# A change to a kernel

A Trainium2 kernel in Tile. Each change is traced through the code before it is run; then its result is given, and at the end why.

## The inputs

From the reference program:

~~~python
kernel_name = 'mk_macaron_d1_jaxref_r8_2745a8'
_drawn_inputs = setup_inputs
def setup_inputs(seed: int=0):
    np.random.seed(seed)
    _w = jnp.asarray
    def _L0_attn_setup():
        import jax, jax.numpy as jnp
        import numpy as np
        import math
        HIDDEN = 256
        NUM_HEADS = 16
        HEAD_SIZE = HIDDEN // NUM_HEADS
        BATCH = 2
        SEQ = 256
        key = jax.random.key(seed)
        k_x, k_wq, k_bq, k_wo, k_bo = jax.random.split(key, 5)
        scale_in = 1.0 / math.sqrt(HIDDEN)
        return {'x': jax.random.normal(k_x, (BATCH, SEQ, HIDDEN), dtype=jnp.float32), 'Wqkv': jax.random.normal(k_wq, (HIDDEN, 3 * HIDDEN), dtype=jnp.float32) * scale_in, 'bqkv': jax.random.normal(k_bq, (3 * HIDDEN,), dtype=jnp.float32) * 0.01, 'Wo': jax.random.normal(k_wo, (HIDDEN, HIDDEN), dtype=jnp.float32) * scale_in, 'bo': jax.random.normal(k_bo, (HIDDEN,), dtype=jnp.float32) * 0.01}
    _L0_attn_in = _L0_attn_setup()
    def _L0_ffn_setup():
        import jax, jax.numpy as jnp
        import numpy as np
        HIDDEN = 256
        N_EXPERTS = 8
        N_SHARED = 2
        TOP_K = 2
        MOE_FF = 176
        SHARED_FF = N_SHARED * MOE_FF
        SCALE = 2.5
        BATCH, SEQ = (2, 128)
        key = jax.random.key(seed)
        ks = jax.random.split(key, 8)
        s = 0.02
        return {'hidden_states': jax.random.normal(ks[0], (BATCH, SEQ, HIDDEN), jnp.float32), 'gate_w': jax.random.normal(ks[1], (N_EXPERTS, HIDDEN), jnp.float32) * s, 'shared_wg': jax.random.normal(ks[2], (SHARED_FF, HIDDEN), jnp.float32) * s, 'shared_wu': jax.random.normal(ks[3], (SHARED_FF, HIDDEN), jnp.float32) * s, 'shared_wd': jax.random.normal(ks[4], (HIDDEN, SHARED_FF), jnp.float32) * s, 'exp_wg': jax.random.normal(ks[5], (N_EXPERTS, MOE_FF, HIDDEN), jnp.float32) * s, 'exp_wu': jax.random.normal(ks[6], (N_EXPERTS, MOE_FF, HIDDEN), jnp.float32) * s, 'exp_wd': jax.random.normal(ks[7], (N_EXPERTS, HIDDEN, MOE_FF), jnp.float32) * s}
    _L0_ffn_in = _L0_ffn_setup()
    _d = {'L0_attn_x': _L0_attn_in['x'], 'L0_attn_Wqkv': _L0_attn_in['Wqkv'], 'L0_attn_bqkv': _L0_attn_in['bqkv'], 'L0_attn_Wo': _L0_attn_in['Wo'], 'L0_attn_bo': _L0_attn_in['bo'], 'L0_ffn_gate_w': _L0_ffn_in['gate_w'], 'L0_ffn_shared_wg': _L0_ffn_in['shared_wg'], 'L0_ffn_shared_wu': _L0_ffn_in['shared_wu'], 'L0_ffn_shared_wd': _L0_ffn_in['shared_wd'], 'L0_ffn_exp_wg': _L0_ffn_in['exp_wg'], 'L0_ffn_exp_wu': _L0_ffn_in['exp_wu'], 'L0_ffn_exp_wd': _L0_ffn_in['exp_wd']}
    _x0 = _d['L0_attn_x']
    _d['L0_attn_x'] = jax.random.normal(jax.random.fold_in(jax.random.key(seed), 1), (4, 512, 256), dtype=_x0.dtype)
    del _x0
    return _d
def setup_inputs(seed=0):
    import zlib
    import numpy as np
    out = dict(_drawn_inputs(seed))
    spreads = {}
    factors = {'L0_attn_bqkv': 4.878,
     'L0_attn_bo': 5.872,
     'L0_ffn_gate_w': 8.569,
     'L0_ffn_shared_wg': 2.893,
     'L0_ffn_shared_wu': 2.862,
     'L0_ffn_shared_wd': 2.857,
     'L0_ffn_exp_wg': 2.721,
     'L0_ffn_exp_wu': 2.692,
     'L0_ffn_exp_wd': 2.679}
    for name, (base, spread) in spreads.items():
        noise = np.random.default_rng([zlib.crc32(name.encode()), seed]).standard_normal(out[name].shape)
        drawn = base * np.exp(spread * noise) if base else spread * noise
        out[name] = jnp.asarray(drawn.astype(out[name].dtype))
    for name, factor in factors.items():
        out[name] = (out[name] * factor).astype(out[name].dtype)
    return out
~~~

## The kernel

This version passes the check below. Parts that the changes do not touch are left out, as marked.

~~~python
from contextlib import ExitStack
import concourse.bass as bass
import concourse.tile as tile
from concourse import mybir
from concourse.masks import make_causal_mask, make_identity, make_lower_triangular
from concourse._compat import with_exitstack
F32 = mybir.dt.float32
I32 = mybir.dt.int32
U32 = mybir.dt.uint32
PE = mybir.EngineType.PE
SP = mybir.EngineType.SP
AF = mybir.ActivationFunctionType
ALU = mybir.AluOpType
AX = mybir.AxisListType
PSUM = bass.MemoryType.PSUM
DRAM = bass.MemoryType.DRAM
P = 128
B = 4
S = 512
D = 256
NT = S // P
KD = D // P
H = 16
HD = 16
NG = 4
NH = 2
E = 8
FE = 176
FS = 352
NC = 3
G2 = 2 * FE
FH = FE // 2
T = B * S
W = D + 16
ROWS = T + P
PADROW = E * ROWS
GROUPS = [range(B), range(B - 1), range(B - 1, B)]
FIRST, MOST, LAST = range(3)
NBS = [len(bs) * S * 2 // P + E - 1 for bs in GROUPS]
NB = max(NBS)
EPS = 1e-5
SCALE = 2.5
MASKED = -10000.0
DROP = -1e30
BIG = 3e38
def rows_of(c):
    return min(P, FS - c * P)
@with_exitstack
def macaron(ctx: ExitStack, tc: tile.TileContext, x_in, wqkv_in, bqkv_in, wo_in, bo_in, gate_in,
            swg_in, swu_in, swd_in, egu_in, ewd_in, out):
    nc = tc.nc
    const = ctx.enter_context(tc.tile_pool(name="const", bufs=1))
    work = ctx.enter_context(tc.tile_pool(name="work", bufs=2))
# ... lines 54 to 65 stand in the diff
    gw = const.tile([P, KD, E], F32, name="gw")
    wsg = const.tile([P, KD, FS], F32, name="wsg")
    wsu = const.tile([P, KD, FS], F32, name="wsu")
    wsd = const.tile([P, NC, D], F32, name="wsd")
    wgu = const.tile([P, KD, E * G2], F32, name="wgu")
    wd = const.tile([FH, 2, E * D], F32, name="wd")
    wqkv = const.tile([P, KD, 3 * D], F32, name="wqkv")
    wo = const.tile([P, KD, D], F32, name="wo")
    bv = const.tile([P, D], F32, name="bv")
    bo = const.tile([P, D], F32, name="bo")
    bqk = const.tile([P, 2, NH], F32, name="bqk")
    load_x(0, nc.sync)
    load_x(1, nc.scalar)
    nc.sync.dma_start(out=gw, in_=gate_in.rearrange("(k p) e -> p k e", p=P))
    nc.scalar.dma_start(out=wsg, in_=swg_in.rearrange("(k p) f -> p k f", p=P))
    nc.sync.dma_start(out=wsu, in_=swu_in.rearrange("(k p) f -> p k f", p=P))
# ... lines 82 to 85 left out
    for lo in (0, E * G2 // 2):
        hi = lo + E * G2 // 2
        nc.sync.dma_start(out=wgu[:, :, lo:hi], in_=egu_in[:, lo:hi].rearrange("(k p) f -> p k f", p=P))
    nc.sync.dma_start(out=wd, in_=ewd_in.rearrange("(c p) n -> p c n", p=FH))
    nc.sync.dma_start(out=wqkv, in_=wqkv_in.rearrange("(k p) n -> p k n", p=P))
    nc.sync.dma_start(out=wo, in_=wo_in.rearrange("(k p) n -> p k n", p=P))
    nc.sync.dma_start(out=bv, in_=bqkv_in[2 * D:3 * D].partition_broadcast(P))
    nc.sync.dma_start(out=bo, in_=bo_in.partition_broadcast(P))
    with nc.allow_non_contiguous_dma(reason="512 biases, once"):
        nc.sync.dma_start(out=bqk, in_=bqkv_in[0:2 * D].rearrange("(s h p) -> p s h", s=2, h=NH))
# ... lines 96 to 102 left out
    triangle = const.tile([P, S], F32, name="triangle")
    nc.gpsimd.memset(triangle, 0.0)
    make_causal_mask(nc, triangle[:, S - P:S], mask_val=DROP)
# ... lines 106 to 111 left out
    nc.gpsimd.affine_select(
        out=nfloor, in_=nfloor, compare_op=ALU.not_equal, fill=BIG,
        base=-(S - 1), pattern=[[P, NT]], channel_multiplier=1,
# ... lines 115 to 120 left out
    token = numbers(const, "token", [[P, B * NT]], channel=1)
# ... lines 122 to 127 left out
    nc.gpsimd.iota(blank[:, D:D + 1], pattern=[[0, 1]], base=T, channel_multiplier=1,
                   allow_small_or_imprecise_dtypes=True)
    nc.gpsimd.memset(blank[:, D + 1:D + 2], -1.0)
# ... lines 131 to 134 left out
    for g in range(len(GROUPS)):
        dispatched[g] = dram.tile([PADROW + P, W], F32, name=f"dispatched{g}")
        returned[g] = dram.tile([2 * T, D], F32, name=f"returned{g}")
    va = const.tile([P, NT, H, 32], F32, name="va")
    spread = [const.tile([P, NT, 4, 32], F32, name=f"spread{v}") for v in range(2)]
    own = const.tile([P, 2], F32, name="own")
    extra = const.tile([P, 2], F32, name="extra")
    qscale = const.tile([P, 2], F32, name="qscale")
    qbias = const.tile([P, 2, NH], F32, name="qbias")
    kbias = const.tile([P, 2, NH], F32, name="kbias")
    def blanks():
        nc.gpsimd.memset(va, 0.0)
        nc.gpsimd.memset(va[:, :, :, 0:1], 1.0)
        for v in range(2):
            nc.gpsimd.memset(spread[v], 0.0)
    def constants():
        blocks = ident.rearrange("p (r c) -> p r c", c=32)
        for v in range(2):
            nc.vector.tensor_reduce(own[:, v:v + 1], blocks[:, :, 16 * v:16 * v + 16], AX.XY, ALU.add)
            at0 = 16 * (1 - v)
            nc.vector.tensor_reduce(extra[:, v:v + 1], blocks[:, :, at0:at0 + 1], AX.XY, ALU.add)
        nc.vector.tensor_scalar(qscale, extra, -0.25, 0.25, ALU.mult, ALU.add)
        for v in range(2):
            nc.vector.tensor_scalar(qbias[:, v], bqk[:, 0], qscale[:, v:v + 1], None, ALU.mult)
            nc.vector.tensor_scalar(
                kbias[:, v], bqk[:, 1], own[:, v:v + 1], extra[:, v:v + 1], ALU.mult, ALU.add
            )
    stats, roots, shifts, normed = {}, {}, {}, {}
    def measure(b, tiles=range(NT)):
        if tiles[0] == 0:
            stats[b] = work.tile([P, NT, 2], F32, tag="mv", name="mv", bufs=4)
        for t in tiles:
            st = work.tile([P, 6], F32, tag="st", name="st", bufs=4)
            nc.vector.bn_stats(st, xs[b][:, t, :])
            nc.vector.bn_aggr(stats[b][:, t, :], st)
    def root(b):
        rs = work.tile([P, NT], F32, tag="rs", name="rs", bufs=4)
        nc.gpsimd.tensor_scalar(rs, stats[b][:, :, 1], EPS, None, ALU.add)
        nc.gpsimd.tensor_tensor(rs, rs, power, ALU.pow)
        roots[b] = rs
    def offset(b):
        shift = work.tile([P, NT], F32, tag="nmr", name="nmr", bufs=4)
        nc.vector.scalar_tensor_tensor(shift, stats[b][:, :, 0], -1.0, roots[b], ALU.mult, ALU.mult)
        shifts[b] = shift
    def scale(b, tiles=range(NT), pool=None):
        if tiles[0] == 0:
            normed[b] = (pool or work).tile([P, NT, W], F32, tag="xn", name="xn", bufs=4 if pool else 2)
        for t in tiles:
            nc.scalar.activation(
                normed[b][:, t, 0:D], xs[b][:, t, :], AF.Identity,
                bias=shifts[b][:, t:t + 1], scale=roots[b][:, t:t + 1],
            )
    def transposed(src, k, dst):
        pt = dense("pt")
        for t in range(NT):
            nc.tensor.transpose(pt[:, t * P:(t + 1) * P], src[:, t, k * P:(k + 1) * P], ident)
        nc.scalar.copy(dst[:, k, :], pt)
# ... lines 192 to 195 left out
    def apart(group, members, ins):
        tc.declare_no_dep(ins, group=group, reason="distinct rows")
        tc.add_to_no_dep_group(group, ins)
        members.append(ins)
    def tick():
        nc.gpsimd.memset(ticked, 0.0)
    def after(ins, others):
        for o in others:
            tc.add_manual_dep(ins, o.name, SYNC, reason="rows written through indices")
# ... lines 205 to 208 left out
    def logits(b, half):
        if half == 0:
            tops[b] = {"pl": dense("pl")[:, 0:NT * E].rearrange("p (t e) -> p t e", e=E)}
        pl = tops[b]["pl"]
        for t in (2 * half, 2 * half + 1):
            for k in range(KD):
                nc.tensor.matmul(
                    pl[:, t, :], lhsT=rowsT[b][:, k, t * P:(t + 1) * P], rhs=gw[:, k, :],
                    start=(k == 0), stop=(k == KD - 1),
                )
    def sigmoid(b, i):
        r = tops[b]
        if i == 0:
            r["sc"] = small("r_sc")
            nc.vector.tensor_scalar(r["sc"], r["pl"], -80.0, None, ALU.max)
            nc.scalar.activation(r["sc"], r["sc"], AF.Exp, scale=-1.0)
        else:
            nc.vector.tensor_scalar(r["sc"], r["sc"], 1.0, None, ALU.add)
            nc.vector.reciprocal(r["sc"], r["sc"])
    def top(b, n):
        r = tops[b]
        if n == 0:
            r["best"] = small("r_best", (P, 2, NT))
            r["hot"] = small("r_hot", (P, 2, NT, E))
            src = r["sc"]
        else:
            src = small("r_rest")
            nc.vector.scalar_tensor_tensor(src, r["hot"][:, 0], -4.0, r["sc"], ALU.mult, ALU.add)
# ... lines 237 to 240 left out
        nc.vector.tensor_tensor(eq, eq, desc, ALU.mult)
# ... lines 242 to 244 left out
    def count(group, b):
        r = tops[b]
        r["both"] = small("r_both")
        nc.vector.tensor_tensor(r["both"], r["hot"][:, 0], r["hot"][:, 1], ALU.add)
# ... lines 249 to 253 left out
        for t in range(NT):
            n = (b - bs[0]) * NT + t
            nc.vector.tensor_tensor(cum[:, n + 1], cum[:, n], r["both"][:, t], ALU.add)
    def label(b):
        xn = normed[b]
        nc.gpsimd.memset(xn[:, :, D + 2:W], 0.0)
        nc.gpsimd.tensor_copy(xn[:, :, D], token[:, NT * b:NT * (b + 1)])
        nc.gpsimd.tensor_copy(xn[:, :, D + 1], tops[b][0])
    def rank(group, b):
# ... lines 263 to 265 left out
        pp = dense("pp")[:, 0:NT * E]
# ... lines 267 to 270 left out
        nc.vector.tensor_tensor(row, pp.rearrange("p (t e) -> p t e", e=E), first_row, ALU.add)
        sel = small("r_sel", (P, 2, NT, E))
        nc.vector.tensor_tensor(sel, r["hot"], row.unsqueeze(1).to_broadcast([P, 2, NT, E]), ALU.mult)
        dest = small("r_dest", (P, 2, NT))
        nc.vector.tensor_reduce(dest, sel, AX.X, ALU.add)
        at = r["at"] = work.tile([P, 2, NT], U32, tag="r_at", name="r_at")
        nc.vector.tensor_copy(at, dest)
    def gate(group, b):
        best = tops[b]["best"]
        den = small("r_den", (P, NT))
        nc.vector.scalar_tensor_tensor(den, best[:, 0], 1e-20, best[:, 1], ALU.add, ALU.add)
        rec = small("r_rec", (P, NT))
        nc.vector.reciprocal(rec, den)
        g = work.tile([P, 2, NT], F32, tag="gate", name="gate", bufs=B + 1)
        nc.vector.scalar_tensor_tensor(
            g, best, 0.5 * SCALE, rec.unsqueeze(1).to_broadcast([P, 2, NT]), ALU.mult, ALU.mult
        )
        gates[group, b] = g
    def send(group, b, i):
        t, n = i // 2, i % 2
        at = tops[b]["at"]
        tick()
        apart(f"moved{group}", moves[group], nc.gpsimd.indirect_dma_start(
            out=dispatched[group][:], out_offset=bass.IndirectOffsetOnAxis(ap=at[:, n, t:t + 1], axis=0),
            in_=normed[b][:, t, :], in_offset=None,
        ).ins)
    def value(ap, engine, top):
        return nc.values_load(
            ap, engines=[engine], min_val=0, max_val=top,
            skip_runtime_bounds_check_because="the table is made from counts that add up to the tokens",
        )
    tables = {}
    def plan(group, pool=None):
        nb, tiles = NBS[group], len(GROUPS[group]) * NT
        spare, used = None if pool else work.tile([P, S], F32, tag="h", name="spare", bufs=NC + 1), [0]
        def small(name, shape, dt=F32, keep=False):
            if pool or keep:
                return (pool or work).tile(list(shape), dt, tag=f"p_{name}{group}", name=f"p_{name}", bufs=1)
# ... lines 309 to 312 left out
        total = dense("total")[:, 0:E]
# ... lines 314 to 318 left out
        nc.vector.tensor_tensor(pads, total, first_row[:, 0], ALU.add)
        for e in range(E):
            r = value(pads[0:1, e:e + 1], SP, PADROW - P)
            apart(f"moved{group}", moves[group], nc.sync.dma_start(
                out=dispatched[group][bass.ds(r, P), :], in_=blank
# ... lines 324 to 330 left out
        nc.vector.tensor_reduce(need, more, AX.X, ALU.add)
        end = small("end", (P, E))
        nc.vector.tensor_tensor_scan(end, ones[:, 0:E], need, 0.0, ALU.mult, ALU.add)
# ... lines 334 to 337 left out
        nc.vector.tensor_reduce(ex, past, AX.X, ALU.add)
        nc.vector.tensor_tensor(past, past, ends, ALU.mult)
# ... lines 340 to 342 left out
        nc.vector.scalar_tensor_tensor(row, st, -float(P), block_row[:, 0:nb], ALU.mult, ALU.add)
        nc.vector.scalar_tensor_tensor(row, ex, float(ROWS), row, ALU.mult, ALU.add)
        rows_i = small("rows", (P, nb), I32, True)
        nc.vector.tensor_scalar(rows_i, row, float(PADROW), None, ALU.min)
        gu_i = small("gu", (P, nb), I32, True)
        nc.vector.tensor_scalar(gu_i, ex, E - 1.0, float(G2), ALU.min, ALU.mult)
        d_i = small("d", (P, nb), I32, True)
        nc.vector.tensor_scalar(d_i, ex, E - 1.0, float(D), ALU.min, ALU.mult)
        number = small("number", (P, nb), keep=True)
        nc.vector.tensor_scalar(number, ex, -1.0, float(E), ALU.mult, ALU.add)
        tables[group] = rows_i, gu_i, d_i, number
    def experts(fp, groups, beside):
        pairs = [(g, list(range(j, min(j + 2, NBS[g])))) for g in groups for j in range(0, NBS[g], 2)]
        xbs, ids, xTs, hbs, hTs = {}, {}, {}, {}, {}
        def load(p):
            g, js = pairs[p]
            xb = fp.tile([P, 2, W], F32, tag="xb", name="xb", bufs=5)
            for i, j in enumerate(js):
                r = value(tables[g][0][0:1, j:j + 1], SP, PADROW)
                ins = nc.sync.dma_start(out=xb[:, i], in_=dispatched[g][bass.ds(r, P), :]).ins
                after(ins, moves[g])
            xbs[p] = xb
# ... lines 365 to 371 stand in the diff
            xT = fp.tile([P, 2, KD, P], F32, tag="xT", name="xT", bufs=2)
            nc.scalar.copy(xT[:, 0:n], pt[:, 0:n])
            xTs[p] = xT
            second = fp.tile([P, 2], F32, tag="second", name="second", bufs=3)
            nc.vector.tensor_tensor(
                second[:, 0:n], xb[:, 0:n, D + 1], tables[g][3][:, j:j + n], ALU.not_equal
            )
            to = fp.tile([P, 2], U32, tag="to", name="to", bufs=6)
            nc.vector.scalar_tensor_tensor(
                to[:, 0:n], second[:, 0:n], float(T), xb[:, 0:n, D], ALU.mult, ALU.add
            )
            ids[p] = to
# ... lines 384 to 401 stand in the diff
            pt = dense("ht")[0:FH].rearrange("p (i c q) -> p i c q", i=2, c=2)
            for i in range(n):
                for c in range(2):
                    nc.tensor.transpose(pt[:, i, c], hb[:, i, c * FH:(c + 1) * FH], ident)
            hT = fp.tile([FH, 2, 2, P], F32, tag="hT", name="hT", bufs=2)
            nc.vector.tensor_copy(hT[:, 0:n], pt[:, 0:n])
            hTs[p] = hT
# ... lines 409 to 415 stand in the diff
                    nc.tensor.matmul(
                        py[:, i], lhsT=hT[:, i, c], rhs=wd[:, c, bass.ds(o, D)],
                        start=(c == 0), stop=(c == 1),
                    )
            y = fp.tile([P, 2, D], F32, tag="yb", name="yb", bufs=3)
            nc.scalar.copy(y[:, 0:n], py[:, 0:n])
            for i in range(n):
                tick()
                apart(f"back{g}", backs[g], nc.gpsimd.indirect_dma_start(
                    out=returned[g][:], out_offset=bass.IndirectOffsetOnAxis(ap=to[:, i:i + 1], axis=0),
                    in_=y[:, i], in_offset=None, bounds_check=2 * T - 1, oob_is_err=False,
                ).ins)
# ... lines 428 to 431 left out
        for s in range(N + 3):
# ... lines 433 to 437 left out
            for f, *args in beside.get(s, ()):
                f(*args)
    fetched = {}
    def fetch(group, b, pool=None, both=False):
        ys = fetched[group, b] = (pool or work).tile(
            [P, 2, NT, D], F32, tag="ys", name="ys", bufs=B if pool else 1
        )
        for q in range(NT // 2):
            for n in range(2):
                lo = n * T + b * S + 2 * q * P
# ... lines 448 to 452 left out
    def merge(group, b, t):
        for n in range(2):
            nc.vector.scalar_tensor_tensor(
                xs[b][:, t], fetched[group, b][:, n, t], gates[group, b][:, n, t:t + 1], xs[b][:, t],
                ALU.mult, ALU.add,
            )
    def weighted(group, b, i):
        t, n = i // 2, i % 2
        y = fetched[group, b][:, n, t]
        nc.scalar.mul(y, y, gates[group, b][:, n, t:t + 1])
    def joined(group, b, i):
        t, n = i // 2, i % 2
        nc.gpsimd.tensor_tensor(xs[b][:, t], xs[b][:, t], fetched[group, b][:, n, t], ALU.add)
    def store(b, q):
        nc.sync.dma_start(
            out=out[b, 2 * q * P:(2 * q + 2) * P, :].rearrange("(n p) d -> p n d", p=P),
            in_=xs[b][:, 2 * q:2 * q + 2],
        )
    hs, halves, pending, waiting = {}, {}, [], []
    UNITS = NC + 2
    def shared(b, i, silu):
# ... lines 474 to 495 stand in the diff
        for i in range(2):
            t = 2 * q + i
            for c in range(NC):
                m = rows_of(c)
                nc.tensor.matmul(
                    po[:, i, :], lhsT=hs[b, c][:m, t * P:(t + 1) * P], rhs=wsd[:m, c, :],
                    start=(c == 0), stop=(c == NC - 1),
                )
        def added():
            xv = xs[b][:, 2 * q:2 * q + 2, :]
            nc.vector.scalar_tensor_tensor(xv, po, halves[b], xv, ALU.mult, ALU.add)
        return added
    def flush():
        while pending:
            pending.pop(0)()
    def fill(silu=True, lag=1):
        flush()
        pending.append(shared(*waiting.pop(0), silu))
        if not lag:
            flush()
    def wait_with(b):
        waiting.extend((b, i) for i in range(UNITS))
    LEAD = 10
    PER = 2 * NT
# ... lines 520 to 565 stand in the diff
            nc.gpsimd.tensor_tensor(bh[:, 1], live[:, 2], live[:, 3], ALU.add)
            nc.gpsimd.tensor_tensor(bh[:, 0], live[:, 1], bh[:, 1], ALU.add)
            sums[b] = [bh[:, 0], bh[:, 1], live[:, 3]]
        def bias(b, q):
            xv = xs[b][:, 2 * q:2 * q + 2]
            nc.gpsimd.tensor_tensor(xv, xv, bo.unsqueeze(1).to_broadcast([P, 2, D]), ALU.add)
        def rows(r):
            return slice(32 * r, 32 * r + 32)
        def max_pair(w, pair):
            b, g, t = w // 16, w // 4 % 4, TILES[w % 4]
# ... lines 576 to 592 stand in the diff
            b, g = j // 4, j % 4
            nc.vector.scalar_tensor_tensor(
                spread[g % 2][:, :, :, 16 * (1 - g % 2)], mxs[b][:, :, 4 * g:4 * g + 4], -1.0,
                nfloor.unsqueeze(2).to_broadcast([P, NT, 4]), ALU.mult, ALU.min,
            )
        def shift(j):
            b, g = j // 4, j % 4
            q, sp = qs[b, g // 2], spread[g % 2]
            pm = dense("pm")
            for t in range(NT):
                nc.tensor.transpose(pm[:, t * P:(t + 1) * P], sp[:, t].rearrange("p r c -> p (r c)"), ident)
            nc.vector.tensor_tensor(q[:, g % 2], q[:, g % 2], pm, ALU.add)
        def exp_pair(w, pair):
            b, g, c = w // 16, w // 4 % 4, w % 4
            half, v, n = g // 2, g % 2, S - c * P
            if w not in prs:
# ... lines 609 to 615 stand in the diff
                )
                nc.scalar.activation(pr[:, i], sc[:, :n], AF.Exp)
            dg = pr[:, 2 * pair:2 * pair + 2, 0:P]
            nc.gpsimd.affine_select(
# ... lines 620 to 638 stand in the diff
        def masked_weight(b):
            we = ap.tile([P, NT, H], F32, tag="we", name="we", bufs=1)
            nc.vector.scalar_tensor_tensor(
                we, mxs[b], -1.0, nfloor.unsqueeze(2).to_broadcast([P, NT, H]), ALU.mult, ALU.min
            )
            nc.vector.tensor_scalar(we, we, -MASKED, MASKED, ALU.min, ALU.add)
            nc.scalar.activation(we, we, AF.Exp)
            wes[b] = we
            os[b] = ap.tile([P, NT, H, 1 + HD], F32, tag="o", name="o")
        def masked(b, t):
            pw = dense("pw")[:, 0:H * (1 + HD)].rearrange("p (h d) -> p h d", d=1 + HD)
            nc.tensor.matmul(pw, lhsT=later, rhs=va[:, t, :, 0:1 + HD], start=True, stop=(t == NT - 1))
            if t < NT - 1:
                nc.tensor.matmul(pw, lhsT=ones, rhs=sums[b][t], start=False, stop=True)
            nc.vector.tensor_tensor(
                os[b][:, t], pw, wes[b][:, t].unsqueeze(2).to_broadcast([P, H, 1 + HD]), ALU.mult
            )
        def normalize(b, t):
            if t == 0:
                ats[b] = ap.tile([P, NT, D], F32, tag="at", name="at")
            pa = dense("pa")
            for g in range(NG):
                nc.tensor.transpose(pa[:, g * P:(g + 1) * P], oTs[b][:, g, t * P:(t + 1) * P], ident)
            o = os[b][:, t]
# ... lines 663 to 669 stand in the diff
        def turn(b, k):
# ... lines 671 to 718 stand in the diff
                if 0 <= u < 2 * NW:
                    max_pair(u // 2, u % 2)
                if 0 <= s < 2 * NW:
                    exp_pair(s // 2, 1 - s % 2)
                for f, args in beside.get(s, []):
                    f(*args)
        fetch(0, 0)
        fill()
        for t in (0, 1):
            merge(0, 0, t)
            measure(0, (t,))
        for i in range(NT, 2 * NT):
            weighted(0, 0, i)
            joined(0, 0, i)
        fill()
        measure(0, (2, 3))
        root(0)
        fill()
        offset(0)
# ... lines 738 to 758 stand in the diff
            send(MOST, b - 1, i)
        gate(MOST, b - 1)
        fill()
        normalize(b, 0)
        normalize(b, 1)
        normalize(b, 2)
        normalize(b, 3)
        fill()
        for k in range(KD):
# ... lines 768 to 777 stand in the diff
        if k == 0:
            rowsT[b] = (pool or work).tile([P, KD, S], F32, tag=tag, name="fT", bufs=B - 1 if pool else 2)
        transposed(normed[b], k, rowsT[b])
    def start(fp):
        def turned(b):
            for k in range(KD):
                turn_out(b, k, None if b == B - 1 else fp)
        def scored(b):
            for half in range(2):
                logits(b, half)
        def choose(b):
            sigmoid(b, 1)
            for n in range(2):
                top(b, n)
            count(FIRST, b)
            label(b)
        def scatter(b):
            rank(FIRST, b)
            for i in range(2 * NT):
                send(FIRST, b, i)
            gate(FIRST, b)
# ... lines 799 to 804 left out
        for b in range(B):
            wait_with(b)
        measure(0)
        root(0)
        measure(1, (0, 1))
        offset(0)
        scale(0, pool=fp)
        measure(1, (2, 3))
        root(1)
        blanks()
        turned(0)
        offset(1)
        scale(1, pool=fp)
        scored(0)
        measure(2)
        root(2)
        measure(3)
        root(3)
        sigmoid(0, 0)
# ... lines 824 to 826 left out
        offset(2)
        scale(2, pool=fp)
        scored(1)
        scatter(0)
        sigmoid(1, 0)
# ... lines 832 to 834 left out
        offset(3)
        scale(3, pool=fp)
# ... lines 837 to 839 left out
        sigmoid(2, 0)
# ... lines 841 to 846 left out
        sigmoid(3, 0)
# ... lines 848 to 852 left out
        flush()
        plan(FIRST, fp)
# ... lines 855 to 857 left out
        flush()
    kept = dram.tile([P, KD, S], F32, name="kept")
    def keep(b):
        nc.sync.dma_start(out=kept, in_=rowsT[b])
    def fetch_kept(b):
        rowsT[b] = work.tile([P, KD, S], F32, tag="xnT", name="kT")
        nc.sync.dma_start(out=rowsT[b], in_=kept)
    with tc.tile_pool(name="experts0", bufs=1) as fp:
        start(fp)
        n = (NBS[FIRST] + 1) // 2
        experts(fp, [FIRST], {s: [(fill,)] for s in (n, n + 1, n + 2)})
    beside = {}
    def at_round(s, f, *args):
# ... lines 871 to 912 stand in the diff
    at_round(127, wait_with, 2)
    at_round(127, wait_with, 3)
    with tc.tile_pool(name="attention", bufs=1) as ap:
        attention(ap, beside)
    with tc.tile_pool(name="experts2", bufs=1) as fp:
        b = B - 1
        steps = {}
        def at_step(s, f, *args):
            steps.setdefault(s, []).append((f, *args))
        at_step(0, offset, b)
        at_step(0, scale, b)
        at_step(0, fill)
        at_step(1, flush)
        for k in range(KD):
            at_step(2, turn_out, b, k, None, "xnT")
        for half in range(2):
            at_step(3, logits, b, half)
        at_step(4, sigmoid, b, 0)
        at_step(5, sigmoid, b, 1)
        for n in range(2):
            at_step(5 + n, top, b, n)
        at_step(6, count, LAST, b)
        at_step(6, label, b)
        at_step(7, rank, LAST, b)
        for i in range(2 * NT):
            at_step(8 + i // 2, send, LAST, b, i)
        at_step(8, gate, LAST, b)
        at_step(9, plan, LAST, fp)
        for s in (10, 11, 12, 13, 14):
            at_step(s, fill)
        at_step(15, flush)
        n = (NBS[MOST] + 1) // 2 + 2
        for c in range(B - 1):
            at_step(n + c, fetch, MOST, c, fp)
            for t in range(NT):
                at_step(n + 2 + 2 * c + t // 2, merge, MOST, c, t)
                if t % 2:
                    at_step(n + 2 + 2 * c + t // 2, store, c, t // 2)
        experts(fp, [MOST, LAST], steps)
        fetch(LAST, b, fp, True)
        for q in range(NT // 2):
            merge(LAST, b, 2 * q)
            for i in (4 * q + 2, 4 * q + 3):
                weighted(LAST, b, i)
                joined(LAST, b, i)
            store(b, q)
def kernel(**inputs):
# ... lines 960 to 963 left out
    heads = np.arange(D).reshape(NH, 4, 2, HD).transpose(0, 2, 1, 3).reshape(D)
    cols = np.concatenate([np.arange(2 * D), 2 * D + heads])
    given = {
        "x": a["attn_x"],
        "wqkv": a["attn_Wqkv"][:, cols],
        "bqkv": a["attn_bqkv"][cols],
        "wo": a["attn_Wo"][heads],
        "bo": a["attn_bo"],
        "gate": a["ffn_gate_w"].T,
# ... lines 973 to 975 left out
        "egu": np.concatenate([a["ffn_exp_wg"], a["ffn_exp_wu"]], axis=1).reshape(E * G2, D).T,
        "ewd": a["ffn_exp_wd"].transpose(2, 0, 1).reshape(FE, E * D),
    }
    nc = bacc.Bacc("TRN2", target_bir_lowering=False, num_devices=1)
    arrays, args = {}, []
    for name, v in given.items():
        v = np.ascontiguousarray(v)
        arrays[f"in_{name}"] = v
        args.append(nc.dram_tensor(f"in_{name}", v.shape, mybir.dt.from_np(v.dtype), kind="ExternalInput").ap())
    args.append(nc.dram_tensor("out", (B, S, D), F32, kind="ExternalOutput").ap())
    with tile.TileContext(nc) as tc:
        macaron(tc, *args)
    r = run_bass_kernel_spmd(nc, [arrays], core_ids=[0])
    return r.results[0]["out"]
~~~

## The check

Each version is built for the chip and then run in the instruction-level simulator with its race detector on. The run must end, and the outputs must be finite and agree with the reference within bounds. A version can fail by a data race, a semaphore race, a deadlock, NaN or inf, wrong values, a read of memory that it has not written, or a refusal by the build. The simulator fills memory that was never written with NaN and refuses most reads of bytes that still belong to an earlier tile. Tile gives a tile its slot at its first write; tiles of one tag take their slots in the order in which the code first writes them, while other ready work may be reordered; a deadlock over slots is found when the kernel is built. The race detector takes semaphore waits and drains, with what follows from them, as order. Queue order serves between TensorE's matmuls and transposes, except in the row-tile case below; on another engine it does not order a compute instruction's write after an earlier compute instruction's read, whatever the distance. It also counts as data races, when nothing orders them, two engines on one PSUM bank and 32-partition quadrant, reads included; two matmuls from different row tiles of one tiling mode into one bank and quadrant; and two Pool instructions in which different Q7 cores both read or both write the same 16 partitions, the cores being counted from each operand's start partition. A wait on an engine's compute instruction covers its earlier compute instructions. Most reads of SBUF or PSUM bytes last written under another tensor's name are refused, padding included.

## Change 1, to the kernel above

~~~diff
--- before.py
+++ after.py
@@ -54,12 +54,10 @@
     dram = ctx.enter_context(tc.tile_pool(name="dram", bufs=1, space=DRAM))
     ps = ctx.enter_context(tc.tile_pool(name="ps", bufs=2, space=PSUM))
     ctx.enter_context(tc.manual_schedule())
-    def pair_of_banks(name):
-        return ps.tile([P, 2, S], F32, tag="pair", name=name)
-    def bank(name, tag="single"):
-        return ps.tile([P, S], F32, tag=tag, name=name)
+    def bank(name, tag, bufs=3):
+        return ps.tile([P, S], F32, tag=tag, name=name, bufs=bufs)
     def dense(name):
-        return bank(name, "dense")
+        return bank(name, "dense", 2)
     xs = [const.tile([P, NT, D], F32, name=f"x{b}") for b in range(B)]
     def load_x(b, eng):
         eng.dma_start(out=xs[b], in_=x_in[b].rearrange("(n p) d -> p n d", p=P))
@@ -365,7 +363,7 @@
         def turn_rows(p):
             g, js = pairs[p]
             xb, n, j = xbs.pop(p), len(js), js[0]
-            pt = bank("xt").rearrange("p (i k q) -> p i k q", i=2, k=KD)
+            pt = bank("xt", "b").rearrange("p (i k q) -> p i k q", i=2, k=KD)
             for i in range(n):
                 for k in range(KD):
                     nc.tensor.transpose(pt[:, i, k], xb[:, i, k * P:(k + 1) * P], ident)
@@ -384,18 +382,22 @@
         def gate_up(p):
             g, js = pairs[p]
             xT, n = xTs.pop(p), len(js)
-            gu = pair_of_banks("gu")
+            a = fp.tile([P, 2, FE], F32, tag="ab", name="ab", bufs=2)
+            hb = fp.tile([P, 2, FE], F32, tag="hb", name="hb", bufs=2)
+            gus = []
             for i, j in enumerate(js):
+                gu = bank("gu", "a")
+                gus.append(gu)
                 o = value(tables[g][1][0:1, j:j + 1], PE, (E - 1) * G2)
                 for k in range(KD):
                     nc.tensor.matmul(
-                        gu[:, i, 0:G2], lhsT=xT[:, i, k], rhs=wgu[:, k, bass.ds(o, G2)],
+                        gu[:, 0:G2], lhsT=xT[:, i, k], rhs=wgu[:, k, bass.ds(o, G2)],
                         start=(k == 0), stop=(k == KD - 1),
                     )
-            a = fp.tile([P, 2, FE], F32, tag="ab", name="ab", bufs=2)
-            nc.scalar.activation(a[:, 0:n], gu[:, 0:n, 0:FE], AF.Silu)
-            hb = fp.tile([P, 2, FE], F32, tag="hb", name="hb", bufs=2)
-            nc.vector.tensor_tensor(hb[:, 0:n], a[:, 0:n], gu[:, 0:n, FE:G2], ALU.mult)
+            for i, gu in enumerate(gus):
+                nc.scalar.activation(a[:, i], gu[:, 0:FE], AF.Silu)
+            for i, gu in enumerate(gus):
+                nc.vector.tensor_tensor(hb[:, i], a[:, i], gu[:, FE:G2], ALU.mult)
             hbs[p] = hb
         def turn_hidden(p):
             hb, n = hbs.pop(p), len(pairs[p][1])
@@ -409,7 +411,7 @@
         def down(p):
             g, js = pairs[p]
             hT, n, to = hTs.pop(p), len(js), ids.pop(p)
-            py = bank("yb").rearrange("p (i d) -> p i d", d=D)
+            py = bank("yb", "b").rearrange("p (i d) -> p i d", d=D)
             for i, j in enumerate(js):
                 o = value(tables[g][2][0:1, j:j + 1], PE, (E - 1) * D)
                 for c in range(2):
@@ -474,22 +476,23 @@
         xnT = rowsT[b]
         if i < NC:
             c, m = i, rows_of(i)
-            gs = pair_of_banks("gs")
-            for n, w in ((0, wsg), (1, wsu)):
+            gs = []
+            for w in (wsg, wsu):
+                gs.append(bank("gs", "a"))
                 for k in range(KD):
                     nc.tensor.matmul(
-                        gs[:m, n], lhsT=w[:, k, c * P:c * P + m], rhs=xnT[:, k, :],
+                        gs[-1][:m], lhsT=w[:, k, c * P:c * P + m], rhs=xnT[:, k, :],
                         start=(k == 0), stop=(k == KD - 1),
                     )
             def gated():
                 h = hs[b, c] = work.tile([P, S], F32, tag="h", name="h", bufs=NC + 1)
                 halves[b] = 0.5 if silu else 0.25
                 if silu:
-                    nc.scalar.activation(h[:m], gs[:m, 0], AF.Silu)
+                    nc.scalar.activation(h[:m], gs[0][:m], AF.Silu)
                 else:
-                    nc.scalar.activation(h[:m], gs[:m, 0], AF.Tanh, scale=0.5)
-                    nc.vector.scalar_tensor_tensor(h[:m], h[:m], 1.0, gs[:m, 0], ALU.add, ALU.mult)
-                nc.vector.tensor_tensor(h[:m], h[:m], gs[:m, 1], ALU.mult)
+                    nc.scalar.activation(h[:m], gs[0][:m], AF.Tanh, scale=0.5)
+                    nc.vector.scalar_tensor_tensor(h[:m], h[:m], 1.0, gs[0][:m], ALU.add, ALU.mult)
+                nc.vector.tensor_tensor(h[:m], h[:m], gs[1][:m], ALU.mult)
             return gated
         q = i - NC
         po = dense("po").rearrange("p (i d) -> p i d", d=D)
@@ -520,46 +523,45 @@
     TILES = [0, 3, 2, 1]
     def attention(ap, beside):
         xnTs, qs, ks, mxs, oTs, prs, os = {}, {}, {}, {}, {}, {}, {}
+        pqs, pvs, pys = {}, {}, {}
         wes, sums, ats, aTs, avs = {}, {}, {}, {}, {}
         def turn_in(b, k):
             if k == 0:
                 xnTs[b] = work.tile([P, KD, S], F32, tag="xnT", name="xnT")
             transposed(normed[b], k, xnTs[b])
-        def project(b, half, s):
-            xnT = xnTs[b]
-            pq = dense("pq")
-            for k in range(KD):
-                c0 = s * D + half * P
-                nc.tensor.matmul(
-                    pq, lhsT=wqkv[:, k, c0:c0 + P], rhs=xnT[:, k, :], start=(k == 0), stop=(k == KD - 1)
-                )
+        def project(b, half, s, k):
+            if k == 0:
+                pqs[b] = dense("pq")
+            pq, c0 = pqs[b], s * D + half * P
+            nc.tensor.matmul(
+                pq, lhsT=wqkv[:, k, c0:c0 + P], rhs=xnTs[b][:, k, :], start=(k == 0), stop=(k == KD - 1)
+            )
+            if k < KD - 1:
+                return
             name = ("qT", "kT")[s]
             to = ap.tile([P, 2, S], F32, tag=name, name=name, bufs=3)
             for v in range(2):
                 if s == 0:
-                    nc.vector.tensor_scalar(
-                        to[:, v], pq, qscale[:, v:v + 1], qbias[:, v, half:half + 1], ALU.mult, ALU.add
+                    bias, scale = qbias[:, v, half:half + 1], qscale[:, v:v + 1]
+                else:
+                    bias, scale = kbias[:, v, half:half + 1], own[:, v:v + 1]
+                nc.scalar.activation(to[:, v], pq, AF.Identity, bias=bias, scale=scale)
+            (qs, ks)[s][b, half] = to
+        def values(b, i, n):
+            if n == 0:
+                pvs[b] = dense("pv").rearrange("p (n d) -> p n d", d=D)
+            pv, t = pvs[b], 2 * i + n
+            for k in range(KD):
+                nc.tensor.matmul(
+                    pv[:, n], lhsT=xnTs[b][:, k, t * P:(t + 1) * P],
+                    rhs=wqkv[:, k, 2 * D:3 * D], start=(k == 0), stop=(k == KD - 1),
+                )
+            if n == 1:
+                for n in range(2):
+                    nc.vector.tensor_tensor(
+                        va[:, 2 * i + n, :, 1:1 + HD], pv[:, n].rearrange("p (h d) -> p h d", d=HD),
+                        bv.rearrange("p (h d) -> p h d", d=HD), ALU.add,
                     )
-                else:
-                    nc.scalar.activation(
-                        to[:, v], pq, AF.Identity, bias=kbias[:, v, half:half + 1], scale=own[:, v:v + 1]
-                    )
-            (qs, ks)[s][b, half] = to
-        def values(b, i):
-            xnT = xnTs[b]
-            pv = dense("pv").rearrange("p (n d) -> p n d", d=D)
-            for n in range(2):
-                t = 2 * i + n
-                for k in range(KD):
-                    nc.tensor.matmul(
-                        pv[:, n], lhsT=xnT[:, k, t * P:(t + 1) * P],
-                        rhs=wqkv[:, k, 2 * D:3 * D], start=(k == 0), stop=(k == KD - 1),
-                    )
-            for n in range(2):
-                nc.vector.tensor_tensor(
-                    va[:, 2 * i + n, :, 1:1 + HD], pv[:, n].rearrange("p (h d) -> p h d", d=HD),
-                    bv.rearrange("p (h d) -> p h d", d=HD), ALU.add,
-                )
         def behind(b):
             bh = ap.tile([P, 2, H, 1 + HD], F32, tag="behind", name="behind")
             live = va[:, :, :, 0:1 + HD]
@@ -576,17 +578,18 @@
             half, v, n = g // 2, g % 2, (t + 1) * P
             if w % 16 == 0 and pair == 0:
                 mxs[b] = ap.tile([P, NT, H], F32, tag="mx", name="mx", bufs=2)
-            sc = pair_of_banks("sm")
+            h = 4 * g + 2 * pair
+            scs = []
             for i in range(2):
                 r = rows(2 * pair + i)
+                scs.append(bank("sm", "a")[:, :n])
                 nc.tensor.matmul(
-                    sc[:, i, :n], lhsT=qs[b, half][r, v, t * P:n], rhs=ks[b, half][r, v, 0:n],
+                    scs[i], lhsT=qs[b, half][r, v, t * P:n], rhs=ks[b, half][r, v, 0:n],
                     start=True, stop=True,
                 )
-            h = 4 * g + 2 * pair
-            for i in range(2):
+            for i, sc in enumerate(scs):
                 nc.vector.tensor_tensor_reduce(
-                    sc[:, i, :n], sc[:, i, :n], triangle[:, S - n:S], 1.0, -BIG, ALU.add, ALU.max,
+                    sc, sc, triangle[:, S - n:S], 1.0, -BIG, ALU.add, ALU.max,
                     mxs[b][:, t, h + i:h + i + 1],
                 )
         def spread_out(j):
@@ -609,7 +612,7 @@
                 prs[w] = ap.tile([P, 4, n], F32, tag=f"pr{c}", name=f"pr{c}", bufs=2 if c < 1 else 1)
             pr = prs[w]
             for i in (2 * pair, 2 * pair + 1):
-                sc = bank("se")
+                sc = bank("se", "b")
                 nc.tensor.matmul(
                     sc[:, :n], lhsT=ks[b, half][rows(i), v, c * P:(c + 1) * P],
                     rhs=qs[b, half][rows(i), v, c * P:S], start=True, stop=True,
@@ -620,19 +623,18 @@
                 out=dg, in_=dg, compare_op=ALU.is_ge, fill=0.0,
                 base=0, pattern=[[0, 2], [1, P]], channel_multiplier=-1,
             )
-        def weigh(j, part):
+        def weigh(j, c):
             b, g = j // 4, j % 4
-            if part == 0:
+            if c == 0:
                 avs[j] = dense("av")
             av = avs[j]
-            for c in (2 * part, 2 * part + 1):
-                pr = prs.pop(4 * j + c)
-                for r in range(4):
-                    nc.tensor.matmul(
-                        av[rows(r), c * P:S], lhsT=va[:, c, 4 * g + r, :], rhs=pr[:, r],
-                        start=(c == 0), stop=(c == NT - 1),
-                    )
-            if part == 1:
+            pr = prs.pop(4 * j + c)
+            for r in range(4):
+                nc.tensor.matmul(
+                    av[rows(r), c * P:S], lhsT=va[:, c, 4 * g + r, :], rhs=pr[:, r],
+                    start=(c == 0), stop=(c == NT - 1),
+                )
+            if c == NT - 1:
                 if g == 0:
                     oTs[b] = ap.tile([P, NG, S], F32, tag="oT", name="oT")
                 nc.scalar.copy(oTs[b][:, g, :], av)
@@ -663,7 +665,7 @@
             nc.vector.tensor_tensor(o, o, pa.rearrange("p (h d) -> p h d", d=32)[:, :, 0:1 + HD], ALU.add)
             rc = ap.tile([P, H], F32, tag="rc", name="rc", bufs=2)
             nc.vector.reciprocal(rc, o[:, :, 0])
-            nc.vector.tensor_tensor(
+            nc.gpsimd.tensor_tensor(
                 ats[b][:, t].rearrange("p (h d) -> p h d", d=HD), o[:, :, 1:1 + HD],
                 rc.unsqueeze(2).to_broadcast([P, H, HD]), ALU.mult,
             )
@@ -671,48 +673,58 @@
             if k == 0:
                 aTs[b] = work.tile([P, KD, S], F32, tag="fT", name="aT")
             transposed(ats[b], k, aTs[b])
-        def output(b, i):
-            aT = aTs[b]
-            py = dense("py").rearrange("p (j d) -> p j d", d=D)
-            for n in range(2):
-                t = 2 * i + n
-                for k in range(KD):
-                    nc.tensor.matmul(
-                        py[:, n], lhsT=aT[:, k, t * P:(t + 1) * P], rhs=wo[:, k, :],
-                        start=(k == 0), stop=(k == KD - 1),
-                    )
-            xv = xs[b][:, 2 * i:2 * i + 2]
-            nc.vector.tensor_tensor(xv, xv, py, ALU.add)
+        def output(b, i, n):
+            if n == 0:
+                pys[b] = dense("py").rearrange("p (j d) -> p j d", d=D)
+            py, t = pys[b], 2 * i + n
+            for k in range(KD):
+                nc.tensor.matmul(
+                    py[:, n], lhsT=aTs[b][:, k, t * P:(t + 1) * P], rhs=wo[:, k, :],
+                    start=(k == 0), stop=(k == KD - 1),
+                )
+            if n == 1:
+                xv = xs[b][:, 2 * i:2 * i + 2]
+                nc.vector.tensor_tensor(xv, xv, py, ALU.add)
         def at_round(s, f, *args):
             beside.setdefault(s, []).append((f, args))
         NW = 16 * B
+        for j in range(4 * B - 1):
+            for c in range(NT):
+                at_round(PER * (j + 1) + c, weigh, j, c)
         for b in range(B):
             r0 = 4 * PER * b
-            last = b == B - 1
             if b > 0:
                 for s, f, *args in (
-                    (-17, turn_in, 0), (-16, turn_in, 1),
-                    (-14, project, 0, 0), (-13, project, 0, 1), (-4, project, 1, 0), (-3, project, 1, 1),
-                    (4, values, 0), (5, values, 1),
+                    (-20, turn_in, 0), (-19, turn_in, 1),
+                    (-17, project, 0, 0, 0), (-17, project, 0, 0, 1),
+                    (-14, project, 0, 1, 0), (-13, project, 0, 1, 1),
+                    (-6, project, 1, 0, 0), (-5, project, 1, 0, 1),
+                    (2, project, 1, 1, 0), (3, project, 1, 1, 1),
+                    (4, values, 0, 0), (5, values, 0, 1), (6, values, 1, 0), (7, values, 1, 1),
                 ):
                     at_round(r0 + s, f, b, *args)
             for s, f, *args in (
-                (7, behind), (9, bias, 0), (11, bias, 1), (22, masked_weight),
-                (24, masked, 0), (26, masked, 1), (28, masked, 2), (30, masked, 3),
+                (8, behind), (9, bias, 0), (11, bias, 1), (22, masked_weight),
+                (28, masked, 0), (29, masked, 1), (30, masked, 2), (31, masked, 3),
             ):
                 at_round(r0 + s, f, b, *args)
-            if not last:
+            if b < B - 2:
                 for s, f, *args in (
-                    (36, normalize, 0), (37, normalize, 1), (38, normalize, 2), (39, normalize, 3),
-                    (41, turn, 0), (42, turn, 1), (44, output, 0), (45, output, 1),
+                    (37, normalize, 0), (38, normalize, 1), (39, normalize, 2), (42, normalize, 3),
+                    (44, turn, 0), (45, turn, 1), (52, output, 0, 0), (53, output, 0, 1),
+                    (55, output, 1, 0), (55, output, 1, 1),
+                ):
+                    at_round(r0 + s, f, b, *args)
+            elif b < B - 1:
+                for s, f, *args in (
+                    (37, normalize, 0), (38, normalize, 1), (39, normalize, 2), (42, normalize, 3),
+                    (44, turn, 0), (44, turn, 1), (45, output, 0, 0), (45, output, 0, 1),
+                    (46, output, 1, 0), (46, output, 1, 1),
                 ):
                     at_round(r0 + s, f, b, *args)
         for j in range(4 * B):
             at_round(PER * j + PER - 1 - LEAD, spread_out, j)
             at_round(PER * j - 2, shift, j)
-            if j < 4 * B - 1:
-                at_round(PER * j + 8, weigh, j, 0)
-                at_round(PER * j + 10, weigh, j, 1)
         def run(first, end):
             for s in range(first, end):
                 u = s + LEAD
@@ -738,21 +750,24 @@
         scale(0)
         for k in range(KD):
             turn_in(0, k)
-        project(0, 0, 0)
-        project(0, 0, 1)
+        for s in range(2):
+            for k in range(KD):
+                project(0, 0, s, k)
         at_round(-9, fill)
-        at_round(-7, flush)
-        at_round(-7, project, 0, 1, 0)
-        at_round(-5, project, 0, 1, 1)
-        at_round(-3, values, 0, 0)
-        at_round(-1, values, 0, 1)
+        at_round(-8, flush)
+        for s in range(2):
+            for k in range(KD):
+                at_round(-8 + 2 * s + k, project, 0, 1, s, k)
+        for i in range(2):
+            for n in range(2):
+                at_round(-4 + 2 * i + n, values, 0, i, n)
         run(-LEAD, 2 * NW)
         b, j = B - 1, 4 * B - 1
         top(b - 1, 1)
         count(MOST, b - 1)
         label(b - 1)
-        weigh(j, 0)
-        weigh(j, 1)
+        for c in range(NT):
+            weigh(j, c)
         fill()
         rank(MOST, b - 1)
         for i in range(2 * NT):
@@ -768,10 +783,12 @@
             turn(b, k)
         plan(MOST)
         fill()
-        output(b, 0)
+        for n in range(2):
+            output(b, 0, n)
         measure(b, (0, 1))
         fill()
-        output(b, 1)
+        for n in range(2):
+            output(b, 1, n)
         measure(b, (2, 3))
         root(b)
     def turn_out(b, k, pool=None, tag="fT"):
@@ -871,42 +888,53 @@
         beside.setdefault(s, []).append((f, args))
     for b in range(1, B):
         r0 = 8 * NT * b
-        at_round(r0 - 41, fetch, 0, b)
+        at_round(r0 - 44 if b > 1 else -LEAD, fetch, FIRST, b)
         for i in range(2 * NT):
-            at_round(r0 - 36 + i, weighted, 0, b, i)
-            at_round(r0 - 35 + i, joined, 0, b, i)
+            at_round(r0 - 39 + i, weighted, FIRST, b, i)
+            at_round(r0 - 38 + i, joined, FIRST, b, i)
         for t in range(NT):
-            at_round(r0 - 28 + t, measure, b, (t,))
-        at_round(r0 - 24, root, b)
-        at_round(r0 - 22, offset, b)
+            at_round(r0 - 36 + 2 * t, measure, b, (t,))
+        at_round(r0 - 29, root, b)
+        at_round(r0 - 27, offset, b)
         for i in range(2):
-            at_round(r0 - 20 + i, scale, b, (2 * i, 2 * i + 1))
-    for b in range(B - 1):
+            at_round(r0 - 26 + i, scale, b, (2 * i, 2 * i + 1))
+    for b in range(B - 2):
         r0 = 8 * NT * b
         for t in range(NT):
-            at_round(r0 + 46 + t, measure, b, (t,))
-        at_round(r0 + 50, root, b)
-        at_round(r0 + 52, offset, b)
+            at_round(r0 + 55 + t, measure, b, (t,))
+        at_round(r0 + 59, root, b)
+        at_round(r0 + 61, offset, b)
         for i in range(2):
-            at_round(r0 + 53 + i, scale, b, (2 * i, 2 * i + 1))
-            at_round(r0 + 55 + i, turn_out, b, i)
-            at_round(r0 + 59 + i, logits, b, i)
-        at_round(r0 + 61, sigmoid, b, 0)
-        at_round(r0 + 62, sigmoid, b, 1)
-        at_round(r0 + 63, top, b, 0)
-        if b < B - 2:
-            at_round(r0 + 64, top, b, 1)
-            at_round(r0 + 65, count, MOST, b)
-            at_round(r0 + 65, label, b)
-            at_round(r0 + 67, rank, MOST, b)
-            for i in range(2 * NT):
-                at_round(r0 + 68 + i, send, MOST, b, i)
-            at_round(r0 + 77, gate, MOST, b)
-    at_round(59, wait_with, 0)
-    for s in (63, 67, 71, 75, 79):
+            at_round(r0 + 62 + i, scale, b, (2 * i, 2 * i + 1))
+            at_round(r0 + 68 + i, turn_out, b, i)
+            at_round(r0 + 71, logits, b, i)
+        at_round(r0 + 72, sigmoid, b, 0)
+        at_round(r0 + 73, sigmoid, b, 1)
+        at_round(r0 + 74, top, b, 0)
+        at_round(r0 + 75, top, b, 1)
+        at_round(r0 + 76, count, MOST, b)
+        at_round(r0 + 76, label, b)
+        at_round(r0 + 77, rank, MOST, b)
+        for i in range(2 * NT):
+            at_round(r0 + 78 + i, send, MOST, b, i)
+        at_round(r0 + 86, gate, MOST, b)
+    b, r0 = B - 2, 8 * NT * (B - 2)
+    for t in range(NT):
+        at_round(r0 + 47 + t, measure, b, (t,))
+    at_round(r0 + 51, root, b)
+    at_round(r0 + 53, offset, b)
+    for i in range(2):
+        at_round(r0 + 54 + i, scale, b, (2 * i, 2 * i + 1))
+        at_round(r0 + 56, turn_out, b, i)
+        at_round(r0 + 59, logits, b, i)
+    at_round(r0 + 60, sigmoid, b, 0)
+    at_round(r0 + 61, sigmoid, b, 1)
+    at_round(r0 + 62, top, b, 0)
+    at_round(70, wait_with, 0)
+    for s in (73, 78, 81, 86, 93):
         at_round(s, fill, False, 0)
-    at_round(89, keep, 1)
-    at_round(104, fetch_kept, 1)
+    at_round(102, keep, 1)
+    at_round(113, fetch_kept, 1)
     at_round(117, wait_with, 1)
     for s in (118, 121, 124, 127):
         at_round(s, fill, False)
~~~

### Trace

1. Hunks in order.
 - PSUM: tags "pair" (2 slots of 2 banks), "single" (2) and "dense" (2) become "a" (3), "b" (3) and "dense" (2).
 - turn_rows and down take "b". gate_up takes one "a" bank per block, with Silu and multiply per block.
 - shared: `gs` becomes two "a" banks.
 - project, values and output are split into parts that keep one dense tile open across calls (`pqs`, `pvs`, `pys`). The q scaling moves to ScalarE.
 - max_pair takes two "a" banks, exp_pair "b". weigh goes from two parts to four.
 - normalize's last multiply moves to GpSimd.
 - The round tables of attention and of the outer schedule are rewritten.

2. Banks: a [P, S] F32 tile is 2 KiB per partition, one bank. 3 + 3 + 2 = 8, as 4 + 2 + 2 = 8 before. G2 = 352 columns fit one bank. The budget closes.

3. Row tiles in max_pair: `r = rows(2 * pair + i)` gives two row tiles, K = 32, each into its own "a" bank. A bank is reused only after the VectorE reduce that reads it, so no two row tiles meet in a bank. exp_pair has one bank per matmul as well.

4. "a" slots: can fill's `gs` pair hold two while max_pair needs two? The fills at 73 to 93 pass lag 0, so `gated` follows at once. The lagged fills from 118 on begin when u = 118 + 10 = 128, where `if 0 <= u < 2 * NW` ends max_pair. That closes.

5. Operands: `nc.gpsimd.tensor_tensor` in normalize reads `o` and `rc`, both SBUF tiles of `ap`, and writes `ats`, SBUF. No PSUM operand, full partitions from 0, so each Q7 core keeps its own 16. The q activation reads PSUM on ScalarE, with `bias=bias, scale=scale` as [P, 1] pointers written in constants(); func(scale·in + bias) equals the former multiply-add. Legal.

6. Accumulation: weigh gives `start=(c == 0)` to four column tiles of `av`, each its own quadrant. The Trainium skill's PSUM page makes the zero region bank × written quadrants, so r = 1 does not clear r = 0. Other work between the parts uses other banks. In values, the second half's start clears bits of the bank, but the first half's k-group is already complete, and bits are not data. The same holds for output.

7. Data order. joined(i) for tile t ends at r0-38+2t+1 and measure(t) runs at r0-36+2t: after it. For b = 0, output(0) ends at 53 and output(1) at 55; measure of t = 0 at 55 stands before output(1) in the list but reads tile 0 only, and tile 2 is measured at 57. For b = 2, outputs end at 110 and measure starts at 111. va is rewritten by values at r0+5 and r0+7, after the previous batch's last weigh at r0+3. oT is first rewritten at r0+43, after normalize(3) at r0+42. All close.

8. SBUF slots. "ys" (1): fetch b = 1 at -10 after batch 0's joins, b = 2 at 20 after b = 1's last join at 1, b = 3 at 52 after 33. "fT" (2): aT0 44-55, rowsT0 68-93, aT1 76-87, rowsT1 100-103, aT2 108-110, rowsT2 from 120. "xnT": 44-71, 76-103, kept at 113. "xn": 62-85 beside 70-77, then 94 on. At most two each. These close.

9. Dense slots: which tiles stay open across rounds? Among others av at 8(j+1)+0..3; pq at r0-14/-13, -6/-5, +2/+3; pv at r0+4/5 and r0+6/7; py at r0+52/53; pl from logits (r0+71) to sigmoid(b, 0) (r0+72). With two slots, a third tile cannot be written while two are open.
 - Rounds 2 and 3 mod 8: av and pq open. At 3 mod 8 weigh is listed before project and closes av. Normalize(3) at 42 (10 mod 32) meets av alone. Closes.
 - Round 69: turn_out's pt beside pv, two. Closes.
 - Round 123: pl (b = 2) beside av, then weigh c = 3 closes av. Closes.
 - Round 86: lag-0 po, then shift's pm, each released. Closes.

10. Round 71, in list order. The outer `at_round` calls run before attention() is entered, so logits(0, 0) and logits(0, 1) come first. Attention's `for b in range(B)` adds b = 1 before b = 2.
 - Round 70: values(2, 1, 0), r0+6 = 64+6, opens pv: `if n == 0: pvs[b] = dense("pv")`. shift(9) at 72-2 = 70 uses the other slot for pm and releases it.
 - Round 71: logits(0, 0) opens pl in pm's slot. Its reader, `nc.vector.tensor_scalar(r["sc"], r["pl"], -80.0, ...)`, is at round 72.
 - Round 71, b = 1: `(39, normalize, 2)` gives 32+39 = 71, and `pa = dense("pa")` needs a third slot.
 - Round 71, b = 2: `(7, values, 1, 1)` gives 64+7 = 71, after normalize. It writes the second half of pv and only then reads it.

11. Can either slot be freed before pa is written? pv's release needs the PE matmuls of values(2, 1, 1), which stand after pa's transposes on PE. pl's release needs the VectorE read of round 72, which stands after `nc.vector.tensor_tensor(o, o, pa...)` of round 71 on VectorE. In written order pa waits for a release behind itself on both paths: a cycle.

12. Does anything move the later work forward? Free reordering could run values(2, 1, 1) or the sigmoid read first. The kernel enters `tc.manual_schedule()`, whose body does not appear; its name, and the round tables, point to written order. This is the one doubt. Were written order not kept, no cycle would remain here.

13. Is it repeated? Round 103: logits(1) at 32+71, normalize(2, 2) at 64+39, pv of b = 3 opened at 102 and closed at 96+7 = 103, listed after b = 2's normalize. The same three tiles. At 39 only pv and pa meet, since no logits falls there. In the old tables values was whole within one call, and pl spanned r0+59 to r0+61 with no other tile open across rounds, so two slots sufficed.

14. Weighing: data order, banks, operands and accumulation close. The split values, together with logits moved to r0+71 and normalize(2) at r0+39, asks for three open dense tiles from two slots at round 71. In written order this is certain and is met when the kernel is built. The forecast is a deadlock over dense slots, with a pass remaining if the scheduler moves the later work up.

Verdict before the run: it deadlocks (chance of passing: 30 in 100).

### Result

The version deadlocked.

~~~text
DeadlockException: Deadlock detected!
Tile pa_3966 (needed by I-3967, InstMatmult from kernel.py::663) is waiting for a slot of tag 'dense' of pool 'ps' (bufs=2); all of that tag's slots are held by pl_3957, pv_3933.
If the tiles on a line above must be live at the same time, raise bufs= for their tag or give some of them another tag.
  line 1014, in kernel: with tile.TileContext(nc) as tc:
~~~

## Trying a fix

Step 10 found this fault: pl_3957 is logits(0)'s tile, pv_3933 the one of values(2, 1), and pa_3966 normalize's third at round 71. A repair can keep pl and pv apart. Moving logits one round serves both batches, round 103 included, and keeps every split.

~~~diff
--- before.py
+++ after.py
@@ -908,5 +908,5 @@
             at_round(r0 + 62 + i, scale, b, (2 * i, 2 * i + 1))
             at_round(r0 + 68 + i, turn_out, b, i)
-            at_round(r0 + 71, logits, b, i)
+            at_round(r0 + 72, logits, b, i)
         at_round(r0 + 72, sigmoid, b, 0)
         at_round(r0 + 73, sigmoid, b, 1)
~~~

At 72 and 104 both halves of logits are listed before sigmoid, which reads pl, and before weigh opens av, while pv closed one round earlier. So pl meets no open dense tile. rowsT[1] is now read until 104, before aT2 at 108. One risk stays hidden: from step 11 of the last experts call, a pending gs pair leaves one "a" slot for two gu tiles. In each engine's own order the first gu is released in time. Chance of passing: 80 in 100.

The patched version passed the check.

The run confirms that the moved logits end the deadlock and that no second fault shows in the check; the patched version was not run on a chip. The patch cures the fault. It gives up the round between logits and their reader, and keeps every split. Moving normalize's third tile to offset 40 in both tables is another place, untested. The forecast's risk from step 11 rested on left-out lines; the pass shows no deadlock there.

## Why change 1 failed

Two rules decide the case, together with the written order that `tc.manual_schedule()` keeps on each engine. By the check's text, tiles of one tag are first written in the order of the code. A slot comes free only after the last use of the tile in it, and the message shows pa waiting for that. With two slots and each engine kept to its written order, two open tiles leave a third without a slot for good when the last use of each waits for work that stands behind the third's first write on its engine, or behind an instruction that needs the third. Before the change, `values` opened, filled and read pv within one call, so no pv was open beside pl and pa. Also, pl was closed at r0+61, before the next batch's normalize began at r0+68; the change moved logits to r0+71, onto the round of normalize(2).

On a chip. The build stops while the instructions are being ordered, so no program exists and nothing reaches a chip.

The trace in hindsight. The forecast was right. Steps 10 and 11 decided it, and the message names the same three tiles and the same tag.

The rounds recount correctly, 103 in step 13 included, except that step 8 keeps rowsT0 open longer than needed: units 3 and 4 of `shared` do not read it, so with the five fills that step 9 assumes its last reader is the fill at 81, and the count of two stands.

Step 4 is incomplete: it weighs the fills at 73 to 93 and from 118, but `at_round(-9, fill)` is also lagged, flushed at -8 while max_pair is already running, and the unit of the `fill()` after `root(0)` stays pending until -9, also beside max_pair; which units they take depends on left-out lines. It also does not weigh the lagged fills at steps 10 to 14 of the last `experts` call against `gate_up`, which opens up to two "a" banks; their order in a step stands in left-out lines too. The patched version passed with all these places unchanged, so none holds a deadlock.

Step 9's list of open dense tiles is incomplete as well: if the five fills from 73 to 93 use up batch 0's units, the lagged fill at 127 takes unit 3 of batch 1 and leaves its po open past the end of the rounds. It meets pw and then av, two at a time, so the two slots suffice there.

Step 12 rested on a guess about `tc.manual_schedule()`. The result settles that doubt: nothing moved the later work ahead of pa.

To carry over. When work is split over rounds of a written schedule, or moved to another round, list every tile of that tag still open at each round, in the order the table runs its entries, and compare the count with the tag's bufs. A count above bufs is a deadlock only where no holder can be released before the new tile is written; otherwise the new tile just waits.
